# Two transformer layers: decay attention, softmax attention, quantized feed-forward blocks

A Trainium2 kernel in Tile, and a series of changes to it. Each change is traced through the code, then its result is given.

Layer 0 runs decay attention and a ternary feed-forward block over 512-token blocks, then layer 1 runs softmax attention and a gated feed-forward block on integer weights. The softmax loop walks 32 units (batch, head group, query half) in steps `s`: `top` finds row maxima for one unit while `expo` works `LAG` steps behind on an earlier one and `weigh` one step after it. Projections and output products are generators of eight parts, picked on even steps and given four `advance` parts per step. PE instructions keep program order through `tc.manual_schedule`, while Tile orders the other engines by dependencies and slots. PSUM is split into three two-bank `ring` slots, one `acc1` bank and one `y` bank.

## The inputs

The reference program's inputs, by name, type and shape:

~~~text
L0_attn_x: float32 [4, 1024, 512]
L0_attn_Wqkv: float32 [512, 1536]
L0_attn_bqkv: float32 [1536]
L0_attn_Wout: float32 [512, 512]
L0_attn_bout: float32 [512]
L0_attn_slopes: float32 [16]
L0_ffn_w_fc: float32 [2048, 512]
L0_ffn_w_proj: float32 [512, 2048]
L1_attn_wq: float32 [512, 512]
L1_attn_wk: float32 [512, 512]
L1_attn_wv: float32 [512, 512]
L1_attn_wo: float32 [512, 512]
L1_ffn_wq_gate: int32 [1408, 512]
L1_ffn_s_gate: float32 [1408]
L1_ffn_wq_up: int32 [1408, 512]
L1_ffn_s_up: float32 [1408]
L1_ffn_wq_down: int32 [512, 1408]
L1_ffn_s_down: float32 [512]
~~~

## The kernel

This version passes the check below. Parts that the changes do not touch are left out, as marked.

~~~python
import math
from collections import deque
from contextlib import ExitStack
import numpy as np
import concourse.bass as bass
import concourse.tile as tile
from concourse import mybir
from concourse.masks import make_identity
from concourse._compat import with_exitstack
F32 = mybir.dt.float32
F32R = mybir.dt.float32r
I32 = mybir.dt.int32
AF = mybir.ActivationFunctionType
ALU = mybir.AluOpType
AX = mybir.AxisListType
P = 128
B, N, D = 4, 1024, 512
NT = B * N
H, HD = 16, 32
KD = D // P
NTILE = NT // P
BLK = 512
TPB = BLK // P
NBLK = NT // BLK
# ... lines 25 to 27 left out
QEPS = 1e-6
@with_exitstack
def kernel_body(ctx, tc, ins, out):
    nc = tc.nc
    PSUM = bass.MemoryType.PSUM
    const = ctx.enter_context(tc.tile_pool(name="const", bufs=1))
    dram = ctx.enter_context(tc.tile_pool(name="dram", bufs=1, space=bass.MemoryType.DRAM))
# ... lines 35 to 37 left out
    def big(name):
        return psum.tile([P, 2, 512], F32, tag="big", name=name)
    def acc(name):
        return psum.tile([P, 512], F32, tag="acc", name=name)
    def tr(name):
        return psum.tile([P, 4, P], F32, tag="tr", name=name)
    x1 = dram.tile([NT, D], F32, tag="x1", name="x1")
    x1_t = x1.rearrange("(t p) d -> t p d", p=P)
    s0 = dram.tile([NT, D], F32, tag="s0", name="s0")
    s0_t = s0.rearrange("(t p) d -> t p d", p=P)
    ident = const.tile([P, P], F32, tag="ident", name="ident")
    make_identity(nc, ident)
    ones = const.tile([P, P], F32, tag="ones", name="ones")
    nc.vector.memset(ones, 1.0)
    eps5 = const.tile([P, 1], F32, tag="eps5", name="eps5")
    nc.vector.memset(eps5, 1e-5)
    eps6 = const.tile([P, 1], F32, tag="eps6", name="eps6")
    nc.vector.memset(eps6, 1e-6)
    less128 = const.tile([P, 1], F32, tag="less128", name="less128")
    nc.vector.memset(less128, -128.0)
    onesr = const.tile([P, P], F32R, tag="onesr", name="onesr")
    nc.vector.tensor_copy(onesr, ones)
    xpool = ctx.enter_context(tc.tile_pool(name="xn", bufs=2, reuse_waits="tile"))
    def xpair(name):
        return [xpool.tile([P, KD, BLK], F32, tag=f"xp{n}", name=f"{name}_{n}") for n in range(2)]
    es1 = ExitStack()
    w0 = es1.enter_context(tc.tile_pool(name="w0", bufs=1, reuse_waits="tile"))
    shared = ("wk", "wq", "wv", "wo")
    def shared_tile(tag, name):
        return w0.tile([P, KD, D], F32, tag=tag, name=name)
    layer0 = ctx.enter_context(ExitStack())
    st0 = [const.tile([P, TPB, 4], F32, tag=f"st0_{i}", name=f"st0_{i}") for i in range(NBLK)]
    st1 = const.tile([P, NTILE, 2], F32, tag="st1", name="st1")
    shift = const.tile([P, NTILE], F32, tag="shift", name="shift")
    one_i = const.tile([P, TPB], I32, tag="one_i", name="one_i")
    nc.vector.memset(one_i, 1)
    xnT_d = [dram.tile([KD, P, N], F32, tag=f"xnT{b}", name=f"xnT_d{b}") for b in range(B)]
    xp0_d = [
        [dram.tile([KD, P, BLK], F32, tag=f"xp0_{i}_{m}", name=f"xp0_d{i}_{m}") for m in range(2)]
        for i in range(NBLK)
    ]
    more_d = dram.tile([NBLK, BLK], F32, tag="more", name="more_d")
    def moments(pool, src, dst, name, pinned=False):
        n = src.shape[1] // 512
        bs = pool.tile([P, n, 6], F32, tag=f"bs{n}", name=f"bs_{name}")
        for c in range(n):
            seen = nc.vector.bn_stats(bs[:, c, :], src[:, c * 512 : (c + 1) * 512])
            if pinned:
                tc.keep_in_program_order(seen)
        nc.vector.bn_aggr(dst, bs.rearrange("p c s -> p (c s)"))
    def inv_std(v, eps):
        nc.scalar.activation(v, v, AF.Sqrt, bias=eps)
        nc.vector.reciprocal(v, v)
    def root(v, eps, pool, name, pinned=False):
        n = v.shape[1]
        w = pool.tile([P, 3, n], F32, tag="rw", name=f"rw_{name}")
        bits = pool.tile([P, n], I32, tag="rb", name=f"rb_{name}")
# ... lines 95 to 107 left out
    def norm1(blk, pool):
        ts = slice(blk * TPB, (blk + 1) * TPB)
        root(st1[:, ts, 1], 1e-5, pool, f"n{blk}", True)
        nc.vector.scalar_tensor_tensor(
            shift[:, ts], st1[:, ts, 0], -1.0, st1[:, ts, 1], ALU.mult, ALU.mult
        )
    def transpose_to(dst, src, name, on_scalar):
        t = tr(f"tr_{name}")
        for k in range(4):
            nc.tensor.transpose(t[:, k, :], src[:, k * P : (k + 1) * P], ident)
        if on_scalar:
            nc.scalar.copy(dst, t)
        else:
            nc.vector.tensor_copy(dst, t)
    NH0 = FF0 // P
    f0w = layer0.enter_context(tc.tile_pool(name="f0w", bufs=1, reuse_waits="tile"))
    f0s = layer0.enter_context(tc.tile_pool(name="f0s", bufs=2, reuse_waits="tile"))
# ... lines 125 to 129 left out
    wpj = [f0w.tile([P, D], F32R, tag=f"wpj{c}", name=f"wpj{c}") for c in range(wpj0)]
# ... lines 131 to 137 left out
    gam = {n: f0w.tile([P, 4], F32, tag=f"gam_{n}", name=f"gam_{n}") for n in chunks}
    part0 = {n: f0w.tile([P, NH0], F32, tag=f"part_{n}", name=f"part_{n}") for n in chunks}
    def raw0(n, c, use):
        w = f0s.tile([P, D], F32, tag="raw", name=f"raw_{n}{c}_{use}")
        tc.keep_in_program_order(nc.sync.dma_start(out=w, in_=chunks[n][c]))
        return w
    def magnitude(n, c, w):
        tc.keep_in_program_order(
            nc.vector.tensor_reduce(
                part0[n][:, c : c + 1], w, AX.X, ALU.add, apply_absolute_value=True
            )
        )
    def thresholds(n):
        tot = tr(f"tot_{n}")[:, 0, :]
        nc.tensor.matmul(tot[:, :NH0], lhsT=ones, rhs=part0[n], start=True, stop=True)
        g = gam[n]
        nc.vector.tensor_reduce(g[:, 0:1], tot[:, :NH0], AX.X, ALU.add)
        nc.vector.tensor_scalar(g[:, 0:1], g[:, 0:1], 1.0 / (FF0 * D), None, ALU.mult)
        nc.vector.tensor_scalar(g[:, 1:2], g[:, 0:1], QEPS, 0.5, ALU.add, ALU.mult)
        nc.vector.tensor_scalar(g[:, 2:3], g[:, 1:2], -1.0, None, ALU.mult)
        nc.vector.tensor_scalar(g[:, 3:4], g[:, 0:1], 0.5, None, ALU.mult)
    def ternary(n, c, w):
# ... lines 160 to 164 left out
        neg = f0s.tile([P, D], F32, tag="neg", name=f"neg_{n}{c}", bufs=1)
# ... lines 166 to 182 left out
    def ffn_in(blk):
        xparts[blk] = xpair(f"xp_{blk}")
        for m in range(2):
            tc.keep_in_program_order(
                nc.sync.dma_start(out=xparts[blk][m], in_=xp0_d[blk][m].rearrange("k p n -> p k n"))
            )
    with ExitStack() as es:
        psum = es.enter_context(
            tc.tile_pool(name="psum0", bufs=2, space=PSUM, reuse_waits="tile")
        )
        wp = es.enter_context(tc.tile_pool(name="a0w", bufs=1, reuse_waits="tile"))
        p2 = es.enter_context(tc.tile_pool(name="a0", bufs=2, reuse_waits="tile"))
        xt = {}
        def load_x(blk):
            for i in range(TPB):
                t = blk * TPB + i
                xt[t] = p2.tile([P, D], F32, tag="x", name=f"x0_{t}", bufs=4)
                nc.sync.dma_start(out=xt[t], in_=x_t[t])
# ... lines 201 to 206 left out
        bqk = wp.tile([P, 8], F32, tag="bqk", name="bqk")
# ... lines 208 to 215 left out
        slb = wp.tile([P, H], F32, tag="slb", name="slb")
        nc.sync.dma_start(out=slb, in_=ins["slopes"].partition_broadcast(P))
        slp = wp.tile([P, 4], F32, tag="slp", name="slp")
        nc.sync.dma_start(out=slp, in_=ins["slopes_p"])
        bdmask = wp.tile([P, P], F32, tag="bdmask", name="bdmask")
        nc.sync.dma_start(out=bdmask, in_=ins["c_bdmask"])
        kj = wp.tile([P, 1], F32, tag="kj", name="kj")
# ... lines 223 to 225 left out
        wout = wp.tile([P, KD, D], F32, tag="wout", name="wout")
        nc.sync.dma_start(out=wout, in_=ins["Wout"].rearrange("(k p) n -> p k n", p=P))
        dec = wp.tile([P, H, P], F32, tag="dec", name="dec")
        qdec = held[0][:, 3 * D :].rearrange("p (g i) -> p g i", i=P)
        kdec = wp.tile([P, H], F32, tag="kdec", name="kdec")
        blkdec = wp.tile([P, 4], F32, tag="blkdec", name="blkdec")
        state = [wp.tile([P, TPB + 1, P], F32, tag=f"st{g}", name=f"state{g}") for g in range(4)]
        xnTs, vs, oTs = {}, {}, {}
        mores = {}
        def moments0(blk):
            st = st0[blk]
            for i in range(TPB):
                t = blk * TPB + i
                moments(p2, xt[t], st[:, i, 0:2], f"a{t}", True)
            nc.vector.tensor_copy(st[:, :, 2], st[:, :, 1])
            inv_std(st[:, :, 1], eps5)
            xnTs[blk] = p2.tile([P, KD, BLK], F32, tag="xnT", name=f"xnT0_{blk}")
            norms0(blk)
        def norms0(blk):
            st = st0[blk]
            nc.vector.tensor_tensor(st[:, :, 3], st[:, :, 1], st[:, :, 1], ALU.mult)
            nc.vector.tensor_tensor(st[:, :, 3], st[:, :, 3], st[:, :, 2], ALU.mult)
            inv_std(st[:, :, 3], eps6)
            nc.gpsimd.dma_start(out=more_d[blk].rearrange("(i p) -> p i", p=P), in_=st[:, :, 3])
        def scale(blk):
            more = mores[blk] = p2.tile([P, BLK], F32, tag="s", name=f"more_{blk}")
            tc.keep_in_program_order(
                nc.sync.dma_start(out=more, in_=more_d[blk].partition_broadcast(P))
            )
            for k in range(KD):
                x = xnTs[blk][:, k, :]
                tc.keep_in_program_order(nc.gpsimd.tensor_tensor(x, x, more, ALU.mult))
        def split(blk, k):
            x = xnTs[blk][:, k, :]
            hi = p2.tile([P, BLK], F32, tag="xn", name=f"hi_{blk}_{k}")
            tc.keep_in_program_order(nc.scalar.copy(hi.bitcast(F32R), x))
            tc.keep_in_program_order(
                nc.vector.tensor_tensor(x.bitcast(F32R), x, hi, ALU.subtract)
            )
            for m, part in enumerate((hi, x)):
                tc.keep_in_program_order(nc.gpsimd.dma_start(out=xp0_d[blk][m][k], in_=part))
        def turn0(blk, i):
            st = st0[blk]
            t = blk * TPB + i
            xn = p2.tile([P, D], F32, tag="xn", name=f"xn0_{t}")
            nc.vector.tensor_scalar(
                xn, xt.pop(t), st[:, i, 0:1], st[:, i, 1:2], ALU.subtract, ALU.mult
            )
            transpose_to(xnTs[blk][:, :, i * P : (i + 1) * P], xn, f"x0_{t}", True)
        def values(blk, i):
            if i == 0:
                vs[blk] = p2.tile([P, TPB, D], F32, tag="v", name=f"v0_{blk}")
            a = acc(f"v0ps_{blk}_{i}")
            for k in range(KD):
                nc.tensor.matmul(
                    a, lhsT=xnTs[blk][:, k, i * P : (i + 1) * P], rhs=wqkv[k][:, 2 * D : 3 * D],
                    start=(k == 0), stop=(k == KD - 1),
                )
            nc.vector.tensor_tensor(vs[blk][:, i, :], a, vb, ALU.add)
        def output(blk, i):
# ... lines 286 to 291 left out
            s = p2.tile([P, D], F32, tag="s", name=f"s0_{blk}_{i}")
            nc.vector.tensor_tensor(s, a, boutb, ALU.add)
            nc.sync.dma_start(out=s0_t[blk * TPB + i], in_=s)
        def project(blk, g):
            nm = f"{blk}_{g}"
            qT = p2.tile([P, BLK], F32, tag="qT", name=f"qT0_{nm}")
            kT = p2.tile([P, BLK], F32, tag="kT", name=f"kT0_{nm}")
# ... lines 299 to 308 left out
            qd = p2.tile([P, TPB, P], F32, tag="qd", name=f"qd0_{nm}")
# ... lines 310 to 314 left out
        def used(blk):
            return TPB if blk % 2 == 0 else TPB - 1
        def turn_k(blk, g, kT):
# ... lines 318 to 322 left out
            kd = p2.tile([P, TPB, P], F32, tag="kd", name=f"kd0_{nm}", bufs=1)
# ... lines 324 to 353 left out
        def scores(blk, g, qT, kT):
# ... lines 355 to 365 left out
            for pair in range(2):
                pt = p2.tile([P, 2, TPB, P], F32, tag="pt", name=f"pt0_{nm}_{pair}", bufs=3)
# ... lines 368 to 375 left out
        def outs(blk, g, qd, pts):
# ... lines 377 to 394 left out
            oTs[blk, g] = p2.tile([P, BLK], F32, tag="oT", name=f"oT0_{nm}", bufs=6)
# ... lines 396 to 398 left out
        xnTs[0] = p2.tile([P, KD, BLK], F32, tag="xnT", name="xnT0_0")
        for i in range(TPB + 1):
            if i < TPB:
                bs = p2.tile([P, 1, 6], F32, tag="bs1", name=f"bs_a{i}")
# ... lines 403 to 414 left out
        with tc.tile_pool(name="decw", bufs=1) as dp:
            cst = dp.tile([P, 3, P], F32, tag="cst", name="cst")
# ... lines 417 to 472 left out
    with ExitStack() as es:
        pp = es.enter_context(
            tc.tile_pool(name="psumf0", bufs=1, space=PSUM, reuse_waits="tile")
        )
        p2 = es.enter_context(tc.tile_pool(name="f0", bufs=2, reuse_waits="tile"))
        def tr0(name):
            return pp.tile([P, KD, P], F32, tag="tr", name=name)
        hparts, sums, mvs, x1s, xnTp = {}, {}, {}, {}, {}
        for c in range(wpj0, NH0):
            wpj.append(p2.tile([P, D], F32R, tag=f"wpj{c}", name=f"wpj{c}", bufs=1))
        rows = p2.tile([P, D], F32, tag="rows", name="rows", bufs=1)
        before = None
        def hidden(blk, c):
            nonlocal before
            xp = xparts[blk]
            a = pp.tile([P, BLK], F32, tag="fc", name=f"fc_{blk}_{c}", bufs=2)
# ... lines 489 to 494 left out
            h = p2.tile([P, BLK], F32, tag="h", name=f"h_{blk}_{c}", bufs=3)
            nc.scalar.activation(h, a, AF.Gelu, scale=gam["fc"][:, 0:1])
            hp = [
                p2.tile([P, BLK], F32R, tag=f"hp{n}", name=f"hp{n}_{blk}_{c}", bufs=10)
# ... lines 499 to 501 left out
            sq = p2.tile([P, BLK], F32, tag="sq", name=f"sq_{blk}_{c}")
            nc.scalar.activation(sq, h, AF.Square)
            nc.vector.tensor_tensor(hp[1], h, hp[0].bitcast(F32), ALU.subtract)
            if c == 0:
                sums[blk] = p2.tile([P, 2, BLK], F32, tag="sums", name=f"sums_{blk}")
# ... lines 507 to 515 left out
        def stats(blk):
# ... lines 517 to 524 left out
            mv = mvs[blk] = p2.tile([P, 4, TPB], F32, tag="mv", name=f"mv_{blk}")
# ... lines 526 to 534 left out
        def proj(blk, i, c):
            t = blk * TPB + i
            if c == 0:
                ds[i] = pp.tile([P, D], F32, tag="pj", name=f"pj_{t}", bufs=5)
            for n in range(2):
                nc.tensor.matmul(
                    ds[i], lhsT=hparts[blk, c][n][:, i * P : (i + 1) * P], rhs=wpj[c],
                    start=(c == 0 and n == 0), stop=(c == NH0 - 1 and n == 1),
                )
        def gate(blk, i):
# ... lines 545 to 547 left out
            x = p2.tile([P, D], F32, tag="xl" if last else "xr", name=f"x0r_{t}")
            nc.sync.dma_start(out=x, in_=x_t[t])
            s = p2.tile([P, D], F32, tag="sl" if last else "s", name=f"s0_{t}")
            nc.sync.dma_start(out=s, in_=s0_t[t])
            sc = mv[:, 3, i : i + 1]
            y = p2.tile([P, D], F32, tag="y", name=f"y0_{t}")
            nc.vector.scalar_tensor_tensor(y, rows, mv[:, 0, i : i + 1], ds.pop(i), ALU.mult, ALU.add)
            th = x1s[t] = p2.tile([P, D], F32, tag="th", name=f"th0_{t}", bufs=5)
            nc.scalar.activation(th, y, AF.Tanh, scale=sc)
            nc.vector.scalar_tensor_tensor(th, th, 1.0, y, ALU.add, ALU.mult)
            nc.vector.scalar_tensor_tensor(th, th, sc, s, ALU.mult, ALU.mult)
            add, queue = (nc.vector, nc.gpsimd) if blk == NBLK - 1 else (nc.gpsimd, nc.sync)
            add.tensor_tensor(th, th, x, ALU.add)
            queue.dma_start(out=x1_t[t], in_=th)
            if blk < NBLK - 1:
                moments(p2, th, st1[:, t, :], f"c{t}")
            elif i == TPB - 1:
                for m in range(t - TPB + 1, t + 1):
                    moments(p2, x1s[m], st1[:, m, :], f"c{m}", True)
        def turn_out(blk, i):
            t = blk * TPB + i
            if i == 0:
                xnTp[blk] = p2.tile([P, KD, BLK], F32, tag="xnTp", name=f"xnTp_{blk}", bufs=1)
            xn = p2.tile([P, D], F32, tag="xn", name=f"xn1_{t}")
            nc.scalar.activation(
                xn, x1s.pop(t), AF.Identity, bias=shift[:, t : t + 1], scale=st1[:, t, 1:2]
            )
            tp = tr0(f"tr_x1_{t}")
            for k in range(KD):
                nc.tensor.transpose(tp[:, k, :], xn[:, k * P : (k + 1) * P], ident)
            nc.scalar.copy(xnTp[blk][:, :, i * P : (i + 1) * P], tp)
            if i == TPB - 1:
                b, h = divmod(blk, 2)
                nc.sync.dma_start(
                    out=xnT_d[b].rearrange("k p n -> p k n")[:, :, h * BLK : (h + 1) * BLK],
                    in_=xnTp.pop(blk),
                )
        es.enter_context(tc.manual_schedule(engines={mybir.EngineType.PE}))
        W = {}
# ... lines 587 to 624 left out
    s1 = dram.tile([NT, D], F32, tag="s1", name="s1")
    s1_t = s1.rearrange("(t p) d -> t p d", p=P)
    sg, su, sg2, sgu = [
        const.tile([P, NH1], F32, tag=n, name=n) for n in ("sg", "su", "sg2", "sgu")
# ... lines 629 to 633 left out
    w1 = es1.enter_context(tc.tile_pool(name="a1w", bufs=1, reuse_waits="tile"))
# ... lines 635 to 641 left out
    def weight(stage, pool, pinned=False):
# ... lines 643 to 651 left out
        if j not in fours:
            tag = quads[j] if j < len(quads) else f"wf{j}"
            fours[j] = pool.tile([P, KD, D], F32, tag=tag, name=f"wf{j}")
# ... lines 655 to 657 left out
        def less():
            if pinned:
                tc.keep_in_program_order(
                    nc.scalar.activation(w, q, AF.Identity, bias=less128)
                )
            else:
                nc.vector.tensor_scalar(w, q, -128.0, None, ALU.add)
# ... lines 665 to 681 left out
    with ExitStack() as es:
        wp = es.enter_context(tc.tile_pool(name="a1c", bufs=1, reuse_waits="tile"))
        p2 = es.enter_context(tc.tile_pool(name="a1", bufs=2, reuse_waits="tile"))
        def ring(name):
            return pp.tile([P, 2, 512], F32, tag="ring", name=name, bufs=3)
        def acc1(name):
            return pp.tile([P, 512], F32, tag="acc1", name=name)
        TB = N // P
        QKS = 1.0 / math.sqrt(HD)
        xnTs, heads = {}, {}
        def load1(b):
            xnTs[b] = xpair(f"xnT1_{b}")
            for h in range(2):
                load = nc.sync.dma_start(
                    out=xnTs[b][h],
                    in_=xnT_d[b].rearrange("k p n -> p k n")[:, :, h * BLK : (h + 1) * BLK],
                )
                if b:
                    tc.keep_in_program_order(load)
        load1(0)
        cs = w1.tile([P, 2, N], F32, tag="cs", name="cs")
        nc.sync.dma_start(out=cs, in_=ins["c_rope"])
        twice = []
        turned_d = [
            dram.tile([8, 512], F32, tag=f"turned{i}", name=f"turned_d{i}") for i in range(2)
        ]
        partner = []
        for i in range(2):
            m2 = wp.tile([P, TPB, HD], F32, tag=f"m2_{i}", name=f"m2_{i}")
            nc.gpsimd.memset(m2, 0.0)
            twice.append(m2)
            rr = wp.tile([P, 512], F32, tag=f"rr_{i}", name=f"rr_{i}")
            nc.gpsimd.memset(rr, 0.0)
            partner.append(rr)
        def cols4(out, lhsT, rhs, start, stop):
            for r0 in range(0, P, HD):
                nc.tensor.matmul(
                    out[r0 : r0 + HD, :], lhsT=lhsT[:, r0 : r0 + HD], rhs=rhs,
                    start=start, stop=stop,
                )
        def late(i):
            t = NTILE - TPB + i
            x = p2.tile([P, D], F32, tag="x", name=f"x1_{t}", bufs=1)
            tc.keep_in_program_order(nc.sync.dma_start(out=x, in_=x1_t[t]))
            xn = p2.tile([P, D], F32, tag="xn", name=f"xn1_{t}", bufs=1)
# ... lines 727 to 730 left out
            )
            return xn
        def late_turn(i, xn):
            cols = slice((TB - TPB + i) * P, (TB - TPB + i + 1) * P)
            tp = acc1(f"tr_x1_l{i}").rearrange("p (k c) -> p k c", c=P)
            for k in range(KD):
                nc.tensor.transpose(tp[:, k, :], xn[:, k * P : (k + 1) * P], ident)
            xt = p2.tile([P, KD, P], F32, tag="xt", name=f"xt_l{i}", bufs=1)
            nc.scalar.copy(xt, tp)
            nc.sync.dma_start(out=xnT_d[B - 1].rearrange("k p n -> p k n")[:, :, cols], in_=xt)
        def heads_in(b, g, bank, queues={}):
            nm = f"{b}_{g}"
            v = p2.tile([P, TB, P], F32, tag="v", name=f"v1_{nm}", bufs=3)
            kT = p2.tile([P, N], F32, tag="wkT", name=f"wkT1_{nm}", bufs=3)
            qT = p2.tile([P, N], F32, tag="wqT", name=f"wqT1_{nm}", bufs=3)
            heads[b, g] = v, kT, qT
            def turned(n, dst, half):
                xnT = xnTs[b][half]
                a = bank(f"{n}1_{nm}_{half}")
                for k in range(KD):
                    for j in range(2):
                        part = slice(j * 256, (j + 1) * 256)
                        cols4(
                            a[:, part], W[n][:, k, g * P : (g + 1) * P], xnT[:, k, part], k == 0 and j == 0, k == KD - 1 and j == 1,
                        )
                        if k < KD - 1 or j == 0:
                            yield
                cols = slice(half * 512, (half + 1) * 512)
                raw = p2.tile([P, 512], F32, tag="raw", name=f"raw_{n}_{nm}_{half}", bufs=3)
                nc.scalar.copy(raw, a)
                rr = partner[half]
                for r0 in range(0, P, HD):
                    swaps = (r0, r0 + HD // 4), (r0 + HD // 4, r0)
                    for queue, (d0, s0) in zip(queues.get((n, half), (nc.sync, nc.sync)), swaps):
                        queue.dma_start(
                            out=rr[d0 : d0 + HD // 4, :], in_=raw[s0 : s0 + HD // 4, :]
                        )
                nc.vector.tensor_tensor(dst[:, cols], a, cs[:, 0, cols], ALU.mult)
                nc.gpsimd.tensor_tensor(rr, rr, cs[:, 1, cols], ALU.mult)
                nc.gpsimd.tensor_tensor(dst[:, cols], dst[:, cols], rr, ALU.add)
                yield
            def straight(half):
                xnT = xnTs[b][half]
                a = bank(f"v1ps_{nm}_{half}")
                for i in range(TPB):
                    for k in range(KD):
                        cols4(
                            a[:, i * P : (i + 1) * P], xnT[:, k, i * P : (i + 1) * P],
                            W["wv"][:, k, g * P : (g + 1) * P], k == 0, k == KD - 1,
                        )
                        if k % 2 and (k < KD - 1 or i < TPB - 1):
                            yield
                nc.scalar.copy(
                    v[:, half * TPB : (half + 1) * TPB, :], a.rearrange("p (c e) -> p c e", e=P)
                )
                yield
            return [turned(n, dst, half) for n, dst in (("wk", kT), ("wq", qT)) for half in range(2)] + [
                straight(half) for half in range(2)
            ]
        def total(z, part, kb, n):
            for h in range(4):
                nc.tensor.matmul(
                    z[h * HD : (h + 1) * HD, :], lhsT=ones[:, :HD], rhs=part[:, h, :],
                    start=(kb == 0), stop=(kb == n - 1),
                )
        def divide(u, yr, z):
            b, g, qh = u
            zs = p2.tile([P, 512], F32, tag="zs", name=f"zs_{b}_{g}_{qh}", bufs=1)
            nc.scalar.copy(zs, z)
            yT = p2.tile([P, 512], F32, tag=f"yT{qh}", name=f"yT_{b}_{g}_{qh}", bufs=5 + qh)
            for c in range(TPB):
                cols = slice(c * P, (c + 1) * P)
                nc.vector.reciprocal(zs[:, cols], zs[:, cols])
            nc.gpsimd.tensor_tensor(yT, yr, zs, ALU.mult)
            yTs[b][g, qh] = yT
        def wo_out(b, qh, yT, bank):
            def chain(i):
                a = bank(f"wo1_{b}_{i}")
                c0 = (i % TPB) * P
                for g in range(4):
                    for j in range(2):
                        cols = slice(j * 256, (j + 1) * 256)
                        cols4(
                            a[:, cols], yT[g, qh][:, c0 : c0 + P], W["wo"][:, g, cols],
                            g == 0 and j == 0, g == 3 and j == 1,
                        )
                        if g < 3 or j == 0:
                            yield
                so = p2.tile([P, D], F32, tag="so", name=f"so_{b}_{i}")
                nc.scalar.copy(so, a)
                nc.sync.dma_start(out=s1_t[b * TB + i], in_=so)
                yield
            return [chain(i) for i in range(qh * TPB, (qh + 1) * TPB)]
        spots = 0
        def spread(name):
            nonlocal spots
            spots += 1
            return ring(name)[:, 0, :] if spots % 2 else acc1(name)
        def advance(parts):
            nonlocal chain
            for _ in range(parts):
                if chain is not None:
                    next(chain)
        def top(u, j, pair, mx):
            b, g, qh = units[u]
            _, kT, qT = heads[b, g]
            qt, n = j // 2, j % 2
            sq = ring(f"sq_{u}_{j}_{pair}")
            q0 = qh * 512 + qt * P
            for hh in range(2):
                r = slice((2 * pair + hh) * HD, (2 * pair + hh + 1) * HD)
                nc.tensor.matmul(
                    sq[:, hh, :], lhsT=qT[r, q0 : q0 + P],
                    rhs=kT[r, n * 512 : (n + 1) * 512], start=True, stop=True,
                )
            nc.vector.tensor_reduce(mx[:, qt, 2 * pair : 2 * pair + 2, n], sq, AX.X, ALU.max)
        def turn_max(u):
            mt = p2.tile([P, TPB, HD], F32, tag="mt", name=f"mt_{u}")
            nc.vector.transpose(
                mt.rearrange("p q c -> p (q c)"), twice[u % 2].rearrange("p q c -> p (q c)")
            )
            at = turned_d[u % 2]
            to = at.rearrange("c (q i b) -> i c q b", q=TPB, i=4)
            for i in range(4):
                nc.sync.dma_start(out=to[i], in_=mt[i * HD : i * HD + 8])
            mTs[u] = p2.tile([P, 512], F32, tag="mT", name=f"mT_{u}")
            for h in range(4):
                nc.sync.dma_start(
                    out=mTs[u][h * HD : h * HD + 2, :], in_=at[2 * h : 2 * h + 2, :]
                )
        def expo(u, kb, pT):
            b, g, qh = units[u]
            _, kT, qT = heads[b, g]
            sks = [ring(f"sk_{u}_{kb}_{pair}") for pair in range(2)]
            for h in range(4):
                r = slice(h * HD, (h + 1) * HD)
                nc.tensor.matmul(
                    sks[h // 2][:, h % 2, :], lhsT=kT[r, kb * P : (kb + 1) * P],
                    rhs=qT[r, qh * 512 : (qh + 1) * 512], start=True, stop=False,
                )
            for h in range(4):
                r = slice(h * HD, h * HD + 2)
                nc.tensor.matmul(
                    sks[h // 2][:, h % 2, :], lhsT=onesr[r, :], rhs=mTs[u][r, :].bitcast(F32R),
                    start=False, stop=True,
                )
            for pair in range(2):
                nc.scalar.activation(
                    pT[:, 2 * pair : 2 * pair + 2, :], sks[pair], AF.Exp, scale=QKS
                )
        def weigh(u, kb, pT, y):
            v = heads[units[u][0], units[u][1]][0]
            for h in range(4):
                r = slice(h * HD, (h + 1) * HD)
                nc.tensor.matmul(
                    y[r, :], lhsT=v[:, kb, r], rhs=pT[:, h, :],
                    start=(kb == 0), stop=(kb == TB - 1),
                )
        loaded = None
        def exps(e):
            if not 0 <= e < TB * nu:
                return
            u, kb = divmod(e, TB)
            pT = pTs[e] = p2.tile([P, 4, 512], F32, tag="pT", name=f"pT_{e}", bufs=3)
            expo(u, kb, pT)
            if u == nu - 2:
                return
            k0 = TB // 2 if u == nu - 1 else 0
            add = nc.vector if e + LAG >= TB * nu else nc.gpsimd
            if kb == k0 + 1:
                parts[u] = p2.tile([P, 4, 512], F32, tag="part", name=f"part_{u}")
                add.tensor_tensor(parts[u], pTs[e - 1], pT, ALU.add)
            elif kb > k0:
                add.tensor_tensor(parts[u], parts[u], pT, ALU.add)
        def raw1(name):
            return p2.tile([P, 512], F32, tag="raw", name=name, bufs=3)
        es.enter_context(tc.manual_schedule(engines={mybir.EngineType.PE}))
        units = [(b, g, qh) for b in range(B) for g in range(4) for qh in range(2)]
        nu, LAG = len(units), TB + 4
        yTs = {b: {} for b in range(B)}
        chain = None
        with tc.tile_pool(name="psumst", bufs=1, space=PSUM, reuse_waits="tile") as ps:
            banks = [ps.tile([P, 512], F32, tag=f"b{i}", name=f"first_{i}") for i in range(8)]
            firsts = [banks[i] for i in (0, 1, 5, 7, 4, 3)]
            queues = {
                ("wk", 0): (nc.sync, nc.scalar),
                ("wk", 1): (nc.sync, nc.gpsimd),
                ("wq", 0): (nc.sync, nc.scalar),
                ("wq", 1): (nc.sync, nc.gpsimd),
            }
            for m, c in enumerate(heads_in(0, 0, lambda name: firsts.pop(0), queues)):
                chain = c
                advance(8)
                if m == 3:
                    norm1(NBLK - 1, p2)
        pp = es.enter_context(
            tc.tile_pool(name="psuma", bufs=1, space=PSUM, reuse_waits="tile")
        )
        must, spare = deque(), deque()
        mx, mTs, pTs, ys, parts, lates, soon = {}, {}, {}, {}, {}, {}, {}
        for s in range(TB * nu + LAG + 1):
            e = s - LAG
            if s % (2 * TB) == 0 and s < TB * nu:
                assert not must
                n = s // (2 * TB) + 1
                if n < 4 * B:
                    b, g = divmod(n, 4)
                    two = (nc.sync, nc.gpsimd) if s == 0 else (nc.sync, nc.sync)
                    must.extend(
                        heads_in(
                            b, g, acc1, {(w, h): two for w in ("wk", "wq") for h in range(2)}
                        )
                    )
                    if g == 3 and b + 1 < B:
                        load1(b + 1)
                left = 2
            if s in soon and s < TB * nu:
                spare.extend(wo_out(*soon.pop(s), acc1))
            if s % 2 == 0:
                chain = None
                if spare and left and s < TB * nu:
                    chain = spare.popleft()
                    left -= 1
                elif must:
                    chain = must.popleft()
            if s == 2 * TB:
                W["wo"] = shared_tile("wo", "wo")
# ... lines 958 to 961 left out
                )
            if s % 4 == 0 and s // 4 < TPB:
                lates[s + 2] = s // 4, late(s // 4)
            if s < TB * nu:
                u, j = divmod(s, TB)
                if j == 0:
                    mx[u] = p2.tile([P, TPB, 4, 2], F32, tag="mx", name=f"mx_{u}")
                for pair in range(2):
                    top(u, j, pair, mx[u])
                if j == TB - 1:
                    m2 = twice[u % 2][:, :, :8].rearrange("p q (h c) -> p q h c", c=2)
                    w = p2.tile([P, TPB, 4, 2], F32, tag="m1", name=f"m1_{u}")
                    nc.vector.tensor_reduce(
                        w[:, :, :, 0], mx.pop(u), AX.X, ALU.max, negate=True
                    )
                    for out, sign in ((w[:, :, :, 1], -1.0), (m2[:, :, :, 0], 1.0)):
                        nc.scalar.activation(
                            out.bitcast(F32R), w[:, :, :, 0], AF.Copy, scale=sign
                        )
                    nc.vector.tensor_reduce(m2[:, :, :, 1], w, AX.X, ALU.add)
            late_exp = s >= TB * nu
            if late_exp:
                exps(e)
            if 1 <= e <= TB * nu:
                u, kb = divmod(e - 1, TB)
                if kb == 0:
                    ys[u] = pp.tile([P, 512], F32, tag="y", name=f"y_{u}")
                weigh(u, kb, pTs[e - 1], ys[u])
                if u >= nu - 2:
                    if kb == 0:
                        z_last = acc1(f"z_{u}")
                    if u < nu - 1 or kb < TB // 2:
                        total(z_last, pTs[e - 1], kb, TB)
                pTs.pop(e - 2, None)
                if kb == TB - 1:
                    yr = p2.tile([P, 512], F32, tag="yr", name=f"yr_{u}", bufs=1)
                    nc.scalar.copy(yr, ys[u])
                    ys[u] = yr
                    if u == nu - 2:
                        divide(units[u], ys.pop(u), z_last)
                        soon[s] = units[u][0], units[u][2], yTs[B - 1]
            held = 0
            zu = (s - 6) // TB - 2
            if s % TB == 0 and 0 < s <= TB * nu:
                turn_max(s // TB - 1)
            if s % TB == 6 and 0 <= zu < nu - 2:
                z = ring(f"z_{zu}")[:, 0, :] if zu == nu - 3 else acc1(f"z_{zu}")
                total(z, parts.pop(zu), 0, 1)
                divide(units[zu], ys.pop(zu), z)
                b, g, qh = units[zu]
                if g == 3:
                    soon[s + 4] = b, qh, yTs[b]
            elif s in lates:
                late_turn(*lates.pop(s))
            else:
                held = 1
                advance(1)
            if not late_exp:
                exps(e)
            advance(4 - held)
            if TB * nu - 12 <= s < TB * nu:
                nxt = weight(raw1, w0, True)
                if loaded:
                    loaded()
# ... lines 1026 to 1039 left out
    def ffn1_slots():
        pp = es1.enter_context(
            tc.tile_pool(name="psumf1", bufs=1, space=PSUM, reuse_waits="tile")
        )
        wp = es1.enter_context(tc.tile_pool(name="f1w", bufs=1, reuse_waits="tile"))
        p2 = es1.enter_context(tc.tile_pool(name="f1", bufs=2, reuse_waits="tile"))
        es1.enter_context(tc.manual_schedule(engines={mybir.EngineType.PE}))
        def stage(name):
            return p2.tile([P, 512], F32, tag="stage", name=name, bufs=6)
# ... lines 1049 to 1051 left out
        sdb = wp.tile([P, D], F32, tag="sdb", name="sdb")
        nc.sync.dma_start(out=sdb, in_=ins["s_down"].partition_broadcast(P))
        hparts, ds = {}, {}
        def gated(blk, c, xp):
            gu = []
            for n in ("gate", "up"):
                a = pp.tile([P, BLK], F32, tag="gu", name=f"{n}_{blk}_{c}", bufs=3)
# ... lines 1059 to 1065 left out
            h = p2.tile([P, BLK], F32, tag="h", name=f"h1_{blk}_{c}", bufs=3)
# ... lines 1067 to 1069 left out
            hp = [
                p2.tile([P, BLK], F32R, tag=f"hp{n}", name=f"hp1{n}_{blk}_{c}", bufs=10)
# ... lines 1072 to 1076 left out
        def down(blk, i, c):
            if c == 0:
                ds[i] = pp.tile([P, D], F32, tag="dn", name=f"dn_{blk}_{i}", bufs=5)
            w = ws["down", c].rearrange("p k n -> p (k n)")
            for n in range(2):
                nc.tensor.matmul(
                    ds[i], lhsT=hparts[blk, c][n][:, i * P : (i + 1) * P], rhs=w,
                    start=(c == 0 and n == 0), stop=(c == NH1 - 1 and n == 1),
                )
        def gate(blk, i):
            t = blk * TPB + i
            s = p2.tile([P, D], F32, tag="s", name=f"s1_{t}", bufs=4)
            nc.sync.dma_start(out=s, in_=s1_t[t])
            x = p2.tile([P, D], F32, tag="x", name=f"x2_{t}", bufs=4)
            nc.sync.dma_start(out=x, in_=x1_t[t])
            z = p2.tile([P, D], F32, tag="z", name=f"z1_{t}", bufs=4)
            th = p2.tile([P, D], F32, tag="th", name=f"th1_{t}", bufs=4)
# ... lines 1094 to 1104 left out
        most = const.tile([P, len(order)], F32, tag="most", name="most")
        for g in range(NH1 * NBLK + 2 + 2 * TPB):
# ... lines 1107 to 1127 left out
            if m == len(order):
                over = const.tile([P, 1], F32, tag="over", name="over")
                nc.vector.tensor_reduce(over, most, AX.X, ALU.max)
            if m == len(order) + 2:
                tot = pp.tile([P, BLK], F32, tag="gu", name="tr_over", bufs=3)[0:1, :P]
                nc.tensor.transpose(tot, over, ident)
                top = const.tile([1, 1], F32, tag="top", name="top")
                nc.vector.tensor_reduce(top, tot, AX.X, ALU.max)
                nc.vector.tensor_scalar(top, top, 4095.5, None, ALU.is_gt)
                again = const.tile([1, 1], I32, tag="again", name="again")
                nc.vector.tensor_copy(again, top)
        return again
    def ffn1_whole():
        nonlocal psum
        psum = es1.enter_context(
            tc.tile_pool(name="psum1w", bufs=2, space=PSUM, reuse_waits="tile")
        )
        wp = es1.enter_context(tc.tile_pool(name="f1ww", bufs=1, reuse_waits="tile"))
        p2 = es1.enter_context(tc.tile_pool(name="f1wp", bufs=2, reuse_waits="tile"))
        sg = wp.tile([P, NH1], F32, tag="sg", name="sgw")
        nc.sync.dma_start(out=sg, in_=ins["s_gate"])
        su = wp.tile([P, NH1], F32, tag="su", name="suw")
        nc.sync.dma_start(out=su, in_=ins["s_up"])
        sdb = wp.tile([P, D], F32, tag="sdb", name="sdbw")
        nc.sync.dma_start(out=sdb, in_=ins["s_down"].partition_broadcast(P))
        sg2 = wp.tile([P, NH1], F32, tag="sg2", name="sg2w")
        nc.vector.tensor_scalar(sg2, sg, 0.5, None, ALU.mult)
        sgu = wp.tile([P, NH1], F32, tag="sgu", name="sguw")
        nc.vector.tensor_tensor(sgu, sg2, su, ALU.mult)
        wg, wu, wd = [], [], []
        def weight(n, c, src, lst):
            q = p2.tile([P, KD, P], I32, tag="wint", name=f"{n}_int{c}w", bufs=4)
            nc.sync.dma_start(out=q, in_=src)
            w = wp.tile([P, KD, P], F32, tag=f"w{n}{c}", name=f"w{n}{c}w")
            nc.vector.tensor_scalar(w, q, -128.0, None, ALU.add)
            lst.append(w)
# ... lines 1164 to 1172 left out
        def prep2(blk):
            for i in range(TPB):
                t = blk * TPB + i
                x2[t] = p2.tile([P, D], F32, tag="x", name=f"x2_{t}w", bufs=8)
                nc.sync.dma_start(out=x2[t], in_=x1_t[t])
            xnT = p2.tile([P, KD, BLK], F32, tag="xnT", name=f"xnT2_{blk}w")
            for i in range(TPB):
                t = blk * TPB + i
                xn = p2.tile([P, D], F32, tag="xn", name=f"xn2_{t}w")
# ... lines 1182 to 1189 left out
        def gated(blk, xnT):
            hs = []
            for c in range(NH1):
# ... lines 1193 to 1199 left out
                h = p2.tile([P, BLK], F32, tag="h", name=f"h1_{blk}_{c}w", bufs=13)
# ... lines 1201 to 1207 left out
        def down(blk, hs):
            for i in range(TPB):
                t = blk * TPB + i
                s = p2.tile([P, D], F32, tag="s", name=f"s1_{t}w")
# ... lines 1212 to 1218 left out
                z = p2.tile([P, D], F32, tag="z", name=f"z1_{t}w")
                nc.vector.tensor_tensor(z, d, sdb, ALU.mult)
                th = p2.tile([P, D], F32, tag="th", name=f"th1_{t}w")
# ... lines 1222 to 1238 left out
def _constants():
# ... lines 1240 to 1246 left out
    inv = (f32(1.0) / f32(10000.0) ** (np.arange(0, HD, 2, dtype=f32) / f32(HD))).astype(f32)
    ang = np.arange(N, dtype=f32)[:, None] * inv[None, :]
    rope = np.zeros((P, 2, N), f32)
    for f in range(P):
        i = f % HD
        if i >= half:
            rope[f, 0] = 1.0
            continue
        low = i < quarter
        rope[f, 0] = np.cos(ang[:, i])
        rope[f, 1] = -np.sin(ang[:, i]) if low else np.sin(ang[:, i])
    return {"c_decay": decay, "c_bdmask": bdmask, "c_kj": kj, "c_rope": rope}
def kernel(
    L0_attn_x, L0_attn_Wqkv, L0_attn_bqkv, L0_attn_Wout, L0_attn_bout, L0_attn_slopes,
    L0_ffn_w_fc, L0_ffn_w_proj, L1_attn_wq, L1_attn_wk, L1_attn_wv, L1_attn_wo,
    L1_ffn_wq_gate, L1_ffn_s_gate, L1_ffn_wq_up, L1_ffn_s_up, L1_ffn_wq_down, L1_ffn_s_down,
):
    import concourse.bacc as bacc
    from concourse.bass_utils import run_bass_kernel_spmd
    a = np.asarray
    bqkv = a(L0_attn_bqkv)
    given = {
        "x": a(L0_attn_x).reshape(NT, D),
        "Wqkv": a(L0_attn_Wqkv),
        "bqk": bqkv[: 2 * D].reshape(8, P).T,
        "bv": bqkv[2 * D :],
        "Wout": a(L0_attn_Wout),
        "bout": a(L0_attn_bout),
        "slopes": a(L0_attn_slopes),
        "slopes_p": np.repeat(a(L0_attn_slopes), HD).reshape(4, P).T,
        "w_fcT": a(L0_ffn_w_fc).T,
        "w_projT": a(L0_ffn_w_proj).T,
        "wqT": a(L1_attn_wq).T,
        "wkT": a(L1_attn_wk).T,
        "wvT": a(L1_attn_wv).T,
        "woT": a(L1_attn_wo).T,
        "wq_gateT": a(L1_ffn_wq_gate).T,
        "wq_upT": a(L1_ffn_wq_up).T,
        "wq_downT": a(L1_ffn_wq_down).T,
        "s_gate": a(L1_ffn_s_gate).reshape(NH1, P).T,
        "s_up": a(L1_ffn_s_up).reshape(NH1, P).T,
        "s_down": a(L1_ffn_s_down),
        **_constants(),
    }
    nc = bacc.Bacc("TRN2", target_bir_lowering=False, num_devices=1)
    arrays, ins = {}, {}
    for name, v in given.items():
        v = np.ascontiguousarray(v)
        arrays[f"in_{name}"] = v
        ins[name] = nc.dram_tensor(
            f"in_{name}", v.shape, mybir.dt.from_np(v.dtype), kind="ExternalInput"
        ).ap()
    out = nc.dram_tensor("out", (NT, D), F32, kind="ExternalOutput").ap()
    with tile.TileContext(nc) as tc:
        kernel_body(tc, ins, out)
    r = run_bass_kernel_spmd(nc, [arrays], core_ids=[0])
    return r.results[0]["out"].reshape(B, N, D)
~~~

## The check

Each version is built for the chip and then run in the instruction-level simulator with its race detector on. The run must end, and the outputs must be finite and agree with the reference within bounds. A version can fail by a data race (a PSUM bank conflict among them), a semaphore race, a deadlock, NaN or inf, wrong values, a read of memory that it has not written, or a refusal by the build. The simulator fills memory that was never written with NaN and refuses most reads of bytes that still belong to an earlier tile. Tile gives a tile its slot at its first write; tiles of one tag take their slots in the order in which the code first writes them, while other ready work may be reordered; a deadlock over slots is found when the kernel is built.

## Change 1, to the kernel above

~~~diff
--- before.py
+++ after.py
@@ -705,6 +705,10 @@
         turned_d = [
             dram.tile([8, 512], F32, tag=f"turned{i}", name=f"turned_d{i}") for i in range(2)
         ]
+        groups_d = [dram.tile([P, 64], F32, tag=f"groups{i}", name=f"groups_d{i}") for i in range(2)]
+        inverse_d = [
+            dram.tile([2, HD, HD], F32, tag=f"inverse{i}", name=f"inverse_d{i}") for i in range(2)
+        ]
         partner = []
         for i in range(2):
             m2 = wp.tile([P, TPB, HD], F32, tag=f"m2_{i}", name=f"m2_{i}")
@@ -793,6 +797,48 @@
                     z[h * HD : (h + 1) * HD, :], lhsT=ones[:, :HD], rhs=part[:, h, :],
                     start=(kb == 0), stop=(kb == n - 1),
                 )
+        def sums_of(u, part, c):
+            if c == 0:
+                groups[u] = p2.tile([P, 64], F32, tag="groups", name=f"groups_{u}", bufs=1)
+            t = p2.tile([P, 256], F32, tag="keys", name=f"keys_{u}_{c}", bufs=1)
+            nc.vector.transpose(t, part.rearrange("p h q -> p (h q)")[:, c * 256 : (c + 1) * 256])
+            nc.vector.tensor_reduce(
+                groups[u][:, 8 * c : 8 * c + 8], t.rearrange("p (c a) -> p c a", a=HD), AX.X, ALU.add
+            )
+        def gather(u):
+            back = p2.tile([P, 64], F32, tag="back", name=f"back_{u}", bufs=1)
+            nc.vector.transpose(back, groups.pop(u))
+            at = groups_d[u % 2]
+            nc.sync.dma_start(out=at, in_=back)
+            sides[u] = p2.tile([P, 256], F32, tag="keys", name=f"sides_{u}", bufs=1)
+            nc.sync.dma_start(
+                out=sides[u][:HD, :].rearrange("c (i x) -> c i x", i=4),
+                in_=at.rearrange("(i c) x -> c i x", i=4),
+            )
+        def invert(u):
+            b, g, qh = units[u]
+            inv = p2.tile([P, 64], F32, tag="inv", name=f"inv_{u}", bufs=1)
+            nc.vector.tensor_reduce(
+                inv[:HD, :], sides.pop(u)[:HD, :].rearrange("c (i x) -> c x i", i=4), AX.X, ALU.add
+            )
+            nc.vector.reciprocal(inv[:HD, :], inv[:HD, :])
+            at = inverse_d[u % 2]
+            nc.sync.dma_start(
+                out=at.rearrange("a c b -> c a b"),
+                in_=inv[:HD, :].rearrange("c (a b) -> c a b", a=2),
+            )
+            zss[u] = p2.tile([P, 512], F32, tag="zs", name=f"zs_{b}_{g}_{qh}", bufs=1)
+            for h in range(4):
+                row = at[h // 2, 16 * (h % 2) : 16 * (h % 2) + 16, :]
+                nc.sync.dma_start(
+                    out=zss[u][h * HD : (h + 1) * HD, :],
+                    in_=row.rearrange("c b -> (c b)").partition_broadcast(HD),
+                )
+        def times(u, yr):
+            b, g, qh = units[u]
+            yT = p2.tile([P, 512], F32, tag=f"yT{qh}", name=f"yT_{b}_{g}_{qh}", bufs=5 + qh)
+            nc.gpsimd.tensor_tensor(yT, yr, zss.pop(u), ALU.mult)
+            yTs[b][g, qh] = yT
         def divide(u, yr, z):
             b, g, qh = u
             zs = p2.tile([P, 512], F32, tag="zs", name=f"zs_{b}_{g}_{qh}", bufs=1)
@@ -927,6 +973,7 @@
             tc.tile_pool(name="psuma", bufs=1, space=PSUM, reuse_waits="tile")
         )
         must, spare = deque(), deque()
+        groups, sides, zss = {}, {}, {}
         mx, mTs, pTs, ys, parts, lates, soon = {}, {}, {}, {}, {}, {}, {}
         for s in range(TB * nu + LAG + 1):
             e = s - LAG
@@ -943,7 +990,7 @@
                     )
                     if g == 3 and b + 1 < B:
                         load1(b + 1)
-                left = 2
+                left = 2 if n < 4 * B else TB
             if s in soon and s < TB * nu:
                 spare.extend(wo_out(*soon.pop(s), acc1))
             if s % 2 == 0:
@@ -979,6 +1026,24 @@
                             out.bitcast(F32R), w[:, :, :, 0], AF.Copy, scale=sign
                         )
                     nc.vector.tensor_reduce(m2[:, :, :, 1], w, AX.X, ALU.add)
+            zu, at = divmod(s - 6, TB)
+            zu -= 2
+            for u, i in ((zu, at), (zu - 1, at + TB)):
+                if 0 <= u < nu - 2:
+                    if i < 4:
+                        for c in (2 * i, 2 * i + 1):
+                            sums_of(u, parts[u], c)
+                        if i == 3:
+                            parts.pop(u)
+                    elif i == 4:
+                        gather(u)
+                    elif i == 6:
+                        invert(u)
+                    elif i == 8:
+                        times(u, ys.pop(u))
+                        b, g, qh = units[u]
+                        if g == 3:
+                            soon[s + 2] = b, qh, yTs[b]
             late_exp = s >= TB * nu
             if late_exp:
                 exps(e)
@@ -994,24 +1059,16 @@
                         total(z_last, pTs[e - 1], kb, TB)
                 pTs.pop(e - 2, None)
                 if kb == TB - 1:
-                    yr = p2.tile([P, 512], F32, tag="yr", name=f"yr_{u}", bufs=1)
+                    yr = p2.tile([P, 512], F32, tag="yr", name=f"yr_{u}")
                     nc.scalar.copy(yr, ys[u])
                     ys[u] = yr
                     if u == nu - 2:
                         divide(units[u], ys.pop(u), z_last)
                         soon[s] = units[u][0], units[u][2], yTs[B - 1]
             held = 0
-            zu = (s - 6) // TB - 2
             if s % TB == 0 and 0 < s <= TB * nu:
                 turn_max(s // TB - 1)
-            if s % TB == 6 and 0 <= zu < nu - 2:
-                z = ring(f"z_{zu}")[:, 0, :] if zu == nu - 3 else acc1(f"z_{zu}")
-                total(z, parts.pop(zu), 0, 1)
-                divide(units[zu], ys.pop(zu), z)
-                b, g, qh = units[zu]
-                if g == 3:
-                    soon[s + 4] = b, qh, yTs[b]
-            elif s in lates:
+            if s in lates:
                 late_turn(*lates.pop(s))
             else:
                 held = 1
~~~

The change replaces the ones-matmul softmax totals for most units with vector transposes, reductions and DRAM round trips, multiplies later from `zss`, and widens `left` in the last window. Two things are to be checked: whether `invert`, `times` and `divide` can take turns in the single `zs` slot without a wait cycle, and whether `groups_d` and `inverse_d` deliver each head's and query's sum to its place in `zss`.

Unit u is handled with i = s - 8u - 22. `invert(u)` takes the `zs` slot at s = 8u + 28, `times` reads it at 8u + 30, and the next `invert` comes at 8u + 36. Only unit 30 crowds this: at s = 260 `divide` follows `invert(29)`, so its copy waits for `times(29)`, written at 262. That multiply needs `yr` of unit 29 (s = 252), the loads into `zss[29]` and a `yT1` slot, which batch 2's chains, picked through s = 246 under `left` = `TB`, have freed. It needs no later PE work, and GpSimd is outside `tc.manual_schedule`, so it can pass `divide`'s multiply. No circle forms.

The Trainium skill's "VectorE: DVE Perf Modes" says this transpose acts on separate 32×32 blocks. Column 32x + r of `part` therefore sums, per key group i, into `groups[u][32i + r, x]`. The second transpose puts column 1024a + 32c + b at `back[32i + c, 32a + b]`; `invert` adds the four groups and stores the sum's reciprocal in `at[a, c, b]`. With a = h // 2 and c from 16·(h % 2), each `row` is 512h + q in query order.

Verdict: it passes the check.

Result: the version passed the check.

## Change 2, on top of change 1

~~~diff
--- before.py
+++ after.py
@@ -841,7 +841,7 @@
             yTs[b][g, qh] = yT
         def divide(u, yr, z):
             b, g, qh = u
-            zs = p2.tile([P, 512], F32, tag="zs", name=f"zs_{b}_{g}_{qh}", bufs=1)
+            zs = p2.tile([P, 512], F32, tag="mT", name=f"zs_{b}_{g}_{qh}")
             nc.scalar.copy(zs, z)
             yT = p2.tile([P, 512], F32, tag=f"yT{qh}", name=f"yT_{b}_{g}_{qh}", bufs=5 + qh)
             for c in range(TPB):
~~~

The change gives the `zs` tile in `divide` the tag `mT` with the pool's default buffers, leaving the tag `zs` to `invert` alone. Two things are to be checked: whether the `mTs` tile whose slot `divide` takes has had its last read in `expo` without a wait cycle, and whether each `zss` tile keeps the `zs` slot until `times` has read it.

Tag `mT` has the pool's two slots. `turn_max` first writes `mTs[u]` at s = 8(u + 1): unit 30 at 248, unit 31 at 256. `divide` for unit 30 writes its `zs` at s = 260, third in that order, so it takes unit 30's slot. `expo` reads `mTs[30]` for the last time at e = 247, which with `LAG` = 12 is s = 259. Those matmuls stand earlier on the PE and wait for nothing that `divide` produces, so the copy follows them without a circle. Unit 31's tile keeps the other slot. Both requests are `[P, 512]` F32 with default buffers.

Tag `zs` now serves `invert` for units 0 to 29. Each tile is written at s = 8u + 28 and read by `times` at 8u + 30; the next first write is at 8u + 36 and waits for that read. `times` also needs a `yT` slot. For unit 29 at s = 262, the seventh `yT1` tile from batch 2's first, the batch 2 chains that read the oldest are picked at 240, 242, 244 and 246, since `left` is `TB` in the last window.

Verdict: it passes the check.

Result: the version passed the check.

## Change 3, on top of change 2

~~~diff
--- before.py
+++ after.py
@@ -1028,18 +1028,18 @@
                     nc.vector.tensor_reduce(m2[:, :, :, 1], w, AX.X, ALU.add)
             zu, at = divmod(s - 6, TB)
             zu -= 2
-            for u, i in ((zu, at), (zu - 1, at + TB)):
+            for u, i in ((zu - 1, at + TB), (zu, at)):
                 if 0 <= u < nu - 2:
-                    if i < 4:
-                        for c in (2 * i, 2 * i + 1):
+                    if i < 6:
+                        for c in ((0, 1), (2,), (3,), (4, 5), (6,), (7,))[i]:
                             sums_of(u, parts[u], c)
-                        if i == 3:
+                        if i == 5:
                             parts.pop(u)
-                    elif i == 4:
+                    elif i == 6:
                         gather(u)
-                    elif i == 6:
+                    elif i == 8:
                         invert(u)
-                    elif i == 8:
+                    elif i == 10:
                         times(u, ys.pop(u))
                         b, g, qh = units[u]
                         if g == 3:
~~~

The change spreads `sums_of` over six steps, moves `gather`, `invert` and `times` two steps later, and handles the older unit first within a step. Two things are to be checked: whether `sides[u]` is read by `invert` before `sums_of` of the next unit takes the single `keys` slot, and whether `parts` and `yr` tiles live until the later `sums_of` and `times` calls.

`gather(u)` now runs at s = 8u + 28 and first writes `sides[u]` in the single `keys` slot. `invert(u)` runs at s = 8u + 30, the step in which `sums_of` for unit u + 1 begins. The loop takes `(zu - 1, at + TB)` first, so the reduction that reads `sides[u]` is written before the transpose that wants the slot; that transpose only waits for it. `groups` also turns over cleanly: read at 8u + 28, rewritten at 8u + 30.

`parts[u]` gets its last add at e = 8u + 7, s = 8u + 19. The six steps read it at s = 8u + 22 to 8u + 27, covering chunks 0 to 7 once each. Two `part` slots exist, and `parts[u + 2]` is first written at e = 8u + 17, s = 8u + 29. `yr` is copied at s = 8u + 20 and read by `times` at 8u + 32; with two slots, its successor but one comes at 8u + 36. Unit 29's `times` falls at s = 264, inside the loop's last step 268, and the batch 2 chains that free its `yT1` slot were picked by s = 246.

Verdict: it passes the check.

Result: the version passed the check.

## Change 4, to the kernel above

~~~diff
--- before.py
+++ after.py
@@ -1001,10 +1001,10 @@
                         divide(units[u], ys.pop(u), z_last)
                         soon[s] = units[u][0], units[u][2], yTs[B - 1]
             held = 0
-            zu = (s - 6) // TB - 2
+            zu = (s - 4) // TB - 2
             if s % TB == 0 and 0 < s <= TB * nu:
                 turn_max(s // TB - 1)
-            if s % TB == 6 and 0 <= zu < nu - 2:
+            elif s % TB == 4 and 0 <= zu < nu - 2:
                 z = ring(f"z_{zu}")[:, 0, :] if zu == nu - 3 else acc1(f"z_{zu}")
                 total(z, parts.pop(zu), 0, 1)
                 divide(units[zu], ys.pop(zu), z)
@@ -1255,7 +1255,8 @@
         low = i < quarter
         rope[f, 0] = np.cos(ang[:, i])
         rope[f, 1] = -np.sin(ang[:, i]) if low else np.sin(ang[:, i])
-    return {"c_decay": decay, "c_bdmask": bdmask, "c_kj": kj, "c_rope": rope}
+    second = -(j % HD == 1).astype(f32)[:, None]
+    return {"c_decay": decay, "c_bdmask": bdmask, "c_kj": kj, "c_second": second, "c_rope": rope}
 def kernel(
     L0_attn_x, L0_attn_Wqkv, L0_attn_bqkv, L0_attn_Wout, L0_attn_bout, L0_attn_slopes,
     L0_ffn_w_fc, L0_ffn_w_proj, L1_attn_wq, L1_attn_wk, L1_attn_wv, L1_attn_wo,
~~~

The change runs `total` and `divide` two steps earlier, joins that test to the `turn_max` test with `elif`, and adds a `c_second` input array. Two things are to be checked: whether `parts[zu]`, `ys[zu]` and the PSUM bank for `z` are ready at `s % TB == 4`, and whether the branches still run each `late_turn` and finish each `chain` before another takes `acc1`.

With `LAG` = 12 the last add into `parts[zu]` belongs to e = 8zu + 7, at s = 8zu + 19; the new test fires at s = 8zu + 20. In that step e - 1 = 8zu + 7, so the block above has just run `nc.scalar.copy(yr, ys[u])` and `ys[u] = yr`. The add needs nothing on the PE later than the `expo` matmuls already issued. The step is even: its new `chain` has not been advanced, and the former one had its eight parts by s - 1, so `acc1` passes to `z` with no PE work outstanding behind it. Unit 29 uses `ring`.

`lates` has keys 2, 6, 10 and 14, none a multiple of 4, so neither earlier branch hides a `late_turn`. Each step still gives four parts: 1 + 3 in the `else`, otherwise `advance(4)`. Chains are queued at s = 8u + 24. For batch 2 that means 200 and 208, with picks at 200, 202, 208, 210, 224, 226, 240 and 242, all below 256 and ahead of unit 29's `yT1` write at 252.

Verdict: it passes the check.

Result: the version passed the check.

## Change 5, on top of change 4

~~~diff
--- before.py
+++ after.py
@@ -559,11 +559,7 @@
             add, queue = (nc.vector, nc.gpsimd) if blk == NBLK - 1 else (nc.gpsimd, nc.sync)
             add.tensor_tensor(th, th, x, ALU.add)
             queue.dma_start(out=x1_t[t], in_=th)
-            if blk < NBLK - 1:
-                moments(p2, th, st1[:, t, :], f"c{t}")
-            elif i == TPB - 1:
-                for m in range(t - TPB + 1, t + 1):
-                    moments(p2, x1s[m], st1[:, m, :], f"c{m}", True)
+            moments(p2, th, st1[:, t, :], f"c{t}")
         def turn_out(blk, i):
             t = blk * TPB + i
             if i == 0:
@@ -702,12 +698,9 @@
         cs = w1.tile([P, 2, N], F32, tag="cs", name="cs")
         nc.sync.dma_start(out=cs, in_=ins["c_rope"])
         twice = []
-        turned_d = [
-            dram.tile([8, 512], F32, tag=f"turned{i}", name=f"turned_d{i}") for i in range(2)
-        ]
         partner = []
         for i in range(2):
-            m2 = wp.tile([P, TPB, HD], F32, tag=f"m2_{i}", name=f"m2_{i}")
+            m2 = wp.tile([P, TPB, P], F32, tag=f"m2_{i}", name=f"m2_{i}")
             nc.gpsimd.memset(m2, 0.0)
             twice.append(m2)
             rr = wp.tile([P, 512], F32, tag=f"rr_{i}", name=f"rr_{i}")
@@ -738,7 +731,7 @@
             xt = p2.tile([P, KD, P], F32, tag="xt", name=f"xt_l{i}", bufs=1)
             nc.scalar.copy(xt, tp)
             nc.sync.dma_start(out=xnT_d[B - 1].rearrange("k p n -> p k n")[:, :, cols], in_=xt)
-        def heads_in(b, g, bank, queues={}):
+        def heads_in(b, g, bank):
             nm = f"{b}_{g}"
             v = p2.tile([P, TB, P], F32, tag="v", name=f"v1_{nm}", bufs=3)
             kT = p2.tile([P, N], F32, tag="wkT", name=f"wkT1_{nm}", bufs=3)
@@ -756,13 +749,12 @@
                         if k < KD - 1 or j == 0:
                             yield
                 cols = slice(half * 512, (half + 1) * 512)
-                raw = p2.tile([P, 512], F32, tag="raw", name=f"raw_{n}_{nm}_{half}", bufs=3)
+                raw = p2.tile([P, 512], F32, tag="raw", name=f"raw_{n}_{nm}_{half}")
                 nc.scalar.copy(raw, a)
                 rr = partner[half]
                 for r0 in range(0, P, HD):
-                    swaps = (r0, r0 + HD // 4), (r0 + HD // 4, r0)
-                    for queue, (d0, s0) in zip(queues.get((n, half), (nc.sync, nc.sync)), swaps):
-                        queue.dma_start(
+                    for d0, s0 in ((r0, r0 + HD // 4), (r0 + HD // 4, r0)):
+                        nc.sync.dma_start(
                             out=rr[d0 : d0 + HD // 4, :], in_=raw[s0 : s0 + HD // 4, :]
                         )
                 nc.vector.tensor_tensor(dst[:, cols], a, cs[:, 0, cols], ALU.mult)
@@ -845,19 +837,11 @@
                 )
             nc.vector.tensor_reduce(mx[:, qt, 2 * pair : 2 * pair + 2, n], sq, AX.X, ALU.max)
         def turn_max(u):
-            mt = p2.tile([P, TPB, HD], F32, tag="mt", name=f"mt_{u}")
-            nc.vector.transpose(
-                mt.rearrange("p q c -> p (q c)"), twice[u % 2].rearrange("p q c -> p (q c)")
-            )
-            at = turned_d[u % 2]
-            to = at.rearrange("c (q i b) -> i c q b", q=TPB, i=4)
-            for i in range(4):
-                nc.sync.dma_start(out=to[i], in_=mt[i * HD : i * HD + 8])
-            mTs[u] = p2.tile([P, 512], F32, tag="mT", name=f"mT_{u}")
-            for h in range(4):
-                nc.sync.dma_start(
-                    out=mTs[u][h * HD : h * HD + 2, :], in_=at[2 * h : 2 * h + 2, :]
-                )
+            tp = ring(f"tr_m_{u}")[:, 0, :] if u == nu - 1 else acc1(f"tr_m_{u}")
+            for i in range(TPB):
+                nc.tensor.transpose(tp[:, i * P : (i + 1) * P], twice[u % 2][:, i, :], ident)
+            mTs[u] = p2.tile([P, 512], F32R, tag="mT", name=f"mT_{u}")
+            nc.scalar.copy(mTs[u], tp)
         def expo(u, kb, pT):
             b, g, qh = units[u]
             _, kT, qT = heads[b, g]
@@ -871,7 +855,7 @@
             for h in range(4):
                 r = slice(h * HD, h * HD + 2)
                 nc.tensor.matmul(
-                    sks[h // 2][:, h % 2, :], lhsT=onesr[r, :], rhs=mTs[u][r, :].bitcast(F32R),
+                    sks[h // 2][:, h % 2, :], lhsT=onesr[r, :], rhs=mTs[u][r, :],
                     start=False, stop=True,
                 )
             for pair in range(2):
@@ -903,22 +887,16 @@
             elif kb > k0:
                 add.tensor_tensor(parts[u], parts[u], pT, ALU.add)
         def raw1(name):
-            return p2.tile([P, 512], F32, tag="raw", name=name, bufs=3)
+            return p2.tile([P, 512], F32, tag="raw", name=name)
         es.enter_context(tc.manual_schedule(engines={mybir.EngineType.PE}))
         units = [(b, g, qh) for b in range(B) for g in range(4) for qh in range(2)]
-        nu, LAG = len(units), TB + 4
+        nu, LAG = len(units), TB + 2
         yTs = {b: {} for b in range(B)}
         chain = None
         with tc.tile_pool(name="psumst", bufs=1, space=PSUM, reuse_waits="tile") as ps:
             banks = [ps.tile([P, 512], F32, tag=f"b{i}", name=f"first_{i}") for i in range(8)]
             firsts = [banks[i] for i in (0, 1, 5, 7, 4, 3)]
-            queues = {
-                ("wk", 0): (nc.sync, nc.scalar),
-                ("wk", 1): (nc.sync, nc.gpsimd),
-                ("wq", 0): (nc.sync, nc.scalar),
-                ("wq", 1): (nc.sync, nc.gpsimd),
-            }
-            for m, c in enumerate(heads_in(0, 0, lambda name: firsts.pop(0), queues)):
+            for m, c in enumerate(heads_in(0, 0, lambda name: firsts.pop(0))):
                 chain = c
                 advance(8)
                 if m == 3:
@@ -935,12 +913,7 @@
                 n = s // (2 * TB) + 1
                 if n < 4 * B:
                     b, g = divmod(n, 4)
-                    two = (nc.sync, nc.gpsimd) if s == 0 else (nc.sync, nc.sync)
-                    must.extend(
-                        heads_in(
-                            b, g, acc1, {(w, h): two for w in ("wk", "wq") for h in range(2)}
-                        )
-                    )
+                    must.extend(heads_in(b, g, acc1))
                     if g == 3 and b + 1 < B:
                         load1(b + 1)
                 left = 2
@@ -969,7 +942,7 @@
                 for pair in range(2):
                     top(u, j, pair, mx[u])
                 if j == TB - 1:
-                    m2 = twice[u % 2][:, :, :8].rearrange("p q (h c) -> p q h c", c=2)
+                    m2 = twice[u % 2].rearrange("p q (h c) -> p q h c", c=HD)
                     w = p2.tile([P, TPB, 4, 2], F32, tag="m1", name=f"m1_{u}")
                     nc.vector.tensor_reduce(
                         w[:, :, :, 0], mx.pop(u), AX.X, ALU.max, negate=True
~~~

The change turns the maxima with PE transposes instead of a DRAM round trip, shortens `LAG`, cuts `raw` to two buffers, uses only the sync queue for swaps, and computes `moments` per tile. Two things are to be checked: whether `turn_max` gets its `acc1` or `ring` bank without a wait cycle, and whether `twice` puts both terms on the `mTs` rows `expo` reads.

`turn_max(u)` runs at s = 8(u + 1), an even step. The `chain` picked there is advanced only afterwards, and its predecessor received four parts in each of two steps, all eight. So the previous `acc1` tile has every matmul earlier on the PE, and its readers need no later PE work; the transposes simply wait for them. `z` comes at s % 8 = 4 and `late_turn` at 2, 6, 10 and 14, so they never share the step. With `LAG` = 10, `z_30` holds `acc1` from s = 251 until `divide` at 258; unit 31's turn at s = 256 takes a `ring` slot instead, whose earlier holders await only reductions, exponentials or copies.

In `twice`, the view with `c=HD` puts the rounded negative maximum in column 32h and the remainder, the sum over `w`, in column 32h + 1. Transposing slice i moves column c to row c and token p to column 128i + p. `expo` reads rows `h * HD` to `h * HD + 2`, exactly these two. It first needs `mTs[u]` at s = 8u + 10, two steps after the copy.

Verdict: it passes the check.

Result: the version passed the check.

## Change 6, on top of change 1

~~~diff
--- before.py
+++ after.py
@@ -990,7 +990,7 @@
                     )
                     if g == 3 and b + 1 < B:
                         load1(b + 1)
-                left = 2 if n < 4 * B else TB
+                left = 2
             if s in soon and s < TB * nu:
                 spare.extend(wo_out(*soon.pop(s), acc1))
             if s % 2 == 0:
~~~

The change sets `left` to 2 in every window, where the last window formerly had `TB`. Two things are to be checked: whether every `wo_out` chain queued in `spare` is run to its end so that all of `s1` is written, and whether the `yT0` and `yT1` slots are released by those chains in time for each later `times` and `divide`.

`times` runs at s = 8u + 30 and sets `soon[s + 2]`, so unit 22 queues four chains at s = 208 and unit 23 four more at 216. The windows from 208, 224 and 240 each take `left` = 2, at 208, 210, 224, 226, 240 and 242: six of eight. The pick requires `s < TB * nu`, which is 256, so the chains for row tiles 6 and 7 of batch 2 stay in `spare`. Their matmuls fall behind the loop's on the PE, which keeps program order.

Tag `yT1` has 5 + 1 = 6 slots, held by units 17, 19, 21, 23, 25 and 27. `times(29)` at s = 262 needs a seventh, so one of these must go, but both leftover chains read the first four, and batch 3's chains, which also need unit 29's `yT1` tile, read the last two. Until `times(29)` runs, `zss[29]`, made at s = 260, keeps the only `zs` slot. `divide` for unit 30, also at 260, cannot copy `z_30`, which keeps the only `acc1` slot. The first matmul into `z_31`, at s = 261, waits for that slot, and the PE cannot pass it to reach the two chains. The circle is closed.

Verdict: it deadlocks.

Result: the version deadlocked.

~~~text
DeadlockException: Deadlock detected!
Tile yT_3_2_1_23303 (needed by I-23304, InstTensorTensor from kernel.py::840) is waiting for a slot of tag 'yT1' of pool 'a1' (bufs=6); all of that tag's slots are held by yT_2_0_1_18158, yT_2_1_1_19087, yT_2_2_1_20016, yT_2_3_1_20945, yT_3_0_1_21874, yT_3_1_1_22760.
Tile zs_3_3_0_23272 (needed by I-23273, InstTensorCopy from kernel.py::845) is waiting for a slot of tag 'zs' of pool 'a1' (bufs=1); all of that tag's slots are held by zs_3_2_1_23244.
Tile z_31_23298 (needed by I-23299, InstMatmult from kernel.py::796) is waiting for a slot of tag 'acc1' of pool 'psuma' (bufs=1); all of that tag's slots are held by z_30_23022.
If the tiles on a line above must be live at the same time, raise bufs= for their tag or give some of them another tag.
  line 1357, in kernel: with tile.TileContext(nc) as tc:
~~~
